# A change to a kernel

A Trainium2 kernel in Tile for eight cores. Each change is traced through the code before it is run; then its result is given, and at the end why.

## The reference

~~~python
import numpy as np
import jax
import jax.numpy as jnp
def _softmax(x, axis=-1):
    return jax.nn.softmax(x, axis=axis)
def _gelu(x):
    return jax.nn.gelu(x, approximate=True)
def _silu(x):
    return jax.nn.silu(x)
def _sigmoid(x):
    return jax.nn.sigmoid(x)
def _layernorm(x, axis=-1, eps=1e-05):
    m = jnp.mean(x, axis=axis, keepdims=True)
    v = jnp.var(x, axis=axis, keepdims=True)
    return (x - m) / jnp.sqrt(v + eps)
def _scatter_add(tgt, idx, src, axis=0):
    return tgt.at[idx].add(src)
def _segment_sum(src, seg, n):
    return jax.ops.segment_sum(src, seg, n)
kernel_name = 'mk_seq_preln_d1_jaxref_r4_a3904e'
def setup_float32(seed: int=0):
    np.random.seed(seed)
    _w = jnp.asarray
    def _L0_attn_setup():
        import jax, jax.numpy as jnp
        from jax import lax
        import numpy as np
        B, S, D = (4, 512, 256)
        D_INNER, D_STATE, D_CONV = (512, 16, 4)
        def silu(v):
            return v * jax.nn.sigmoid(v)
        key = jax.random.key(0)
        ks = jax.random.split(key, 7)
        return {'x': jax.random.normal(ks[0], (B, S, D), jnp.float32), 'w_in': jax.random.normal(ks[1], (D, 2 * D_INNER), jnp.float32) * 0.02, 'conv_w': jax.random.normal(ks[2], (D_INNER, 1, D_CONV), jnp.float32) * 0.1, 'conv_b': jax.random.normal(ks[3], (D_INNER,), jnp.float32) * 0.01, 'w_B': jax.random.normal(ks[4], (D_INNER, D_STATE), jnp.float32) * 0.02, 'w_C': jax.random.normal(ks[5], (D_STATE, D_INNER), jnp.float32) * 0.02, 'w_out': jax.random.normal(ks[6], (D_INNER, D), jnp.float32) * 0.02}
    _L0_attn_in = _L0_attn_setup()
    def _L0_ffn_setup():
        import jax, jax.numpy as jnp
        import numpy as np
        TOP_K = 2
        key = jax.random.key(0)
        ks = jax.random.split(key, 6)
        B, S, D, E = (8, 1024, 256, 8)
        s = 1.0 / np.sqrt(D)
        return {'x': jax.random.normal(ks[0], (B, S, D), dtype=jnp.float32), 'Wr': jax.random.normal(ks[1], (D, E), dtype=jnp.float32) * s, 'br': jnp.zeros((E,), dtype=jnp.float32), 'W1': jax.random.normal(ks[2], (E, D, D), dtype=jnp.float32) * s, 'b1': jnp.zeros((E, D), dtype=jnp.float32), 'W2': jax.random.normal(ks[3], (E, D, D), dtype=jnp.float32) * s, 'b2': jnp.zeros((E, D), dtype=jnp.float32)}
    _L0_ffn_in = _L0_ffn_setup()
    _d = {'L0_attn_x': _L0_attn_in['x'], 'L0_attn_w_in': _L0_attn_in['w_in'], 'L0_attn_conv_w': _L0_attn_in['conv_w'], 'L0_attn_conv_b': _L0_attn_in['conv_b'], 'L0_attn_w_B': _L0_attn_in['w_B'], 'L0_attn_w_C': _L0_attn_in['w_C'], 'L0_attn_w_out': _L0_attn_in['w_out'], 'L0_ffn_Wr': _L0_ffn_in['Wr'], 'L0_ffn_br': _L0_ffn_in['br'], 'L0_ffn_W1': _L0_ffn_in['W1'], 'L0_ffn_b1': _L0_ffn_in['b1'], 'L0_ffn_W2': _L0_ffn_in['W2'], 'L0_ffn_b2': _L0_ffn_in['b2']}
    _x0 = _d['L0_attn_x']
    _d['L0_attn_x'] = jax.random.normal(jax.random.fold_in(jax.random.key(0), 1), (8, 1024, 256), dtype=_x0.dtype)
    del _x0
    return _d
def reference_float32(L0_attn_x, L0_attn_w_in, L0_attn_conv_w, L0_attn_conv_b, L0_attn_w_B, L0_attn_w_C, L0_attn_w_out, L0_ffn_Wr, L0_ffn_br, L0_ffn_W1, L0_ffn_b1, L0_ffn_W2, L0_ffn_b2):
    def _L0_attn_ref(x, w_in, conv_w, conv_b, w_B, w_C, w_out):
        import jax, jax.numpy as jnp
        from jax import lax
        import numpy as np
        B, S, D = (4, 512, 256)
        D_INNER, D_STATE, D_CONV = (512, 16, 4)
        def silu(v):
            return v * jax.nn.sigmoid(v)
        d_inner = conv_w.shape[0]
        d_conv = conv_w.shape[2]
        xz = x @ w_in
        xp, z = jnp.split(xz, 2, axis=-1)
        xc = lax.conv_general_dilated(xp.transpose(0, 2, 1), conv_w, window_strides=(1,), padding=[(d_conv - 1, 0)], dimension_numbers=('NCH', 'OIH', 'NCH'), feature_group_count=d_inner)
        xc = (xc + conv_b[None, :, None]).transpose(0, 2, 1)
        xc = silu(xc)
        h0 = jnp.zeros((xc.shape[0], w_B.shape[1]), xc.dtype)
        def step(h, xt):
            h = h * 0.9 + 0.1 * (xt @ w_B)
            return (h, h @ w_C)
        _, ys = lax.scan(step, h0, xc.transpose(1, 0, 2))
        y = ys.transpose(1, 0, 2) * silu(z)
        return y @ w_out
    def _L0_ffn_ref(x, Wr, br, W1, b1, W2, b2):
        import jax, jax.numpy as jnp
        import numpy as np
        TOP_K = 2
        k = TOP_K
        scores0 = x[:, 0, :] @ Wr + br
        _, idx = jax.lax.top_k(scores0, k)
        W1g, b1g = (W1[idx], b1[idx])
        W2g, b2g = (W2[idx], b2[idx])
        h = jnp.einsum('bsd,bkde->bkse', x, W1g) + b1g[:, :, None, :]
        h = jax.nn.gelu(h, approximate=False)
        o = jnp.einsum('bkse,bkef->bksf', h, W2g) + b2g[:, :, None, :]
        return jnp.sum(o, axis=1) / k
    x = L0_attn_x
    x = x + _L0_attn_ref(_layernorm(x, axis=-1), L0_attn_w_in, L0_attn_conv_w, L0_attn_conv_b, L0_attn_w_B, L0_attn_w_C, L0_attn_w_out)
    x = x + _L0_ffn_ref(_layernorm(x, axis=-1), L0_ffn_Wr, L0_ffn_br, L0_ffn_W1, L0_ffn_b1, L0_ffn_W2, L0_ffn_b2)
    return x
_drawn_inputs = setup_float32
def setup_float32(seed=0):
    import zlib
    import numpy as np
    out = dict(_drawn_inputs(seed))
    spreads = {'L0_ffn_br': (0.0, 0.1), 'L0_ffn_b1': (0.0, 0.8), 'L0_ffn_b2': (0.0, 2.0)}
    factors = {'L0_attn_w_in': 8.0,
     'L0_attn_conv_w': 8.0,
     'L0_attn_conv_b': 8.0,
     'L0_attn_w_B': 8.0,
     'L0_attn_w_C': 8.0,
     'L0_attn_w_out': 8.0,
     'L0_ffn_Wr': 3.65,
     'L0_ffn_W1': 3.131,
     'L0_ffn_W2': 2.772}
    for name, (base, spread) in spreads.items():
        noise = np.random.default_rng([zlib.crc32(name.encode()), seed]).standard_normal(out[name].shape)
        drawn = base * np.exp(spread * noise) if base else spread * noise
        out[name] = jnp.asarray(drawn.astype(out[name].dtype))
    for name, factor in factors.items():
        out[name] = (out[name] * factor).astype(out[name].dtype)
    return out
def setup_inputs():
    return {k: jnp.asarray(v).astype(jnp.bfloat16) for k, v in setup_float32(0).items()}
def reference(**inputs):
    out = reference_float32(**{k: v.astype(jnp.float32) for k, v in inputs.items()})
    return jax.tree.map(lambda v: v.astype(jnp.bfloat16), out)
~~~

## The kernel

This version passes the check below.

~~~python
import numpy as np
import concourse.bass as bass
from concourse import mybir
from concourse.libnrt import (
    PhysicalAddress,
    get_dma_mask_from_physical,
    logical_to_physical_core_id,
)
F32 = mybir.dt.float32
BF = mybir.dt.bfloat16
U32 = mybir.dt.uint32
ALU = mybir.AluOpType
ACT = mybir.ActivationFunctionType
ENG = mybir.EngineType
S, D, DI, NS, NE = 1024, 256, 512, 16, 8
EPS = 1e-5
def input_shard_spec():
    return {"L0_attn_x": (("core_a", "core_b", "hbm"), None, None)}
def kernel(tc, ins, outs):
    nc = tc.nc
    x, w_in = ins["L0_attn_x"], ins["L0_attn_w_in"]
    conv_w, conv_b = ins["L0_attn_conv_w"], ins["L0_attn_conv_b"]
    w_B, w_C, w_out = ins["L0_attn_w_B"], ins["L0_attn_w_C"], ins["L0_attn_w_out"]
    Wr, br = ins["L0_ffn_Wr"], ins["L0_ffn_br"]
    W1, b1, W2, b2 = (ins["L0_ffn_" + n] for n in ("W1", "b1", "W2", "b2"))
    out = outs[0]
    ident_d = nc.inline_tensor(
        np.concatenate([np.eye(128), np.tile(np.eye(32), (4, 1))], axis=1).astype(np.float32),
        name="ident_tbl",
    )
    with (
        tc.tile_pool(name="const", bufs=1) as cp,
        tc.tile_pool(name="work", bufs=1) as wp,
        tc.tile_pool(name="small", bufs=2) as sp,
        tc.tile_pool(name="ps", bufs=8, space=bass.MemoryType.PSUM) as pp,
    ):
        def psum(dt=F32, n=512):
            return pp.tile([128, n], dt, name="ps", tag="ps")
        xs = [cp.tile([128, 2, D], BF, name=f"x{g}") for g in range(4)]
        xv = x[0].rearrange("(g p j) d -> g p j d", g=4, p=128)
        wi = cp.tile([128, 2, 2 * DI], BF, name="wi")
        wiv = w_in.rearrange("(k p) n -> p k n", p=128)
        nc.sync.dma_start(out=xs[0][:], in_=xv[0])
        nc.scalar.dma_start(out=xs[1][:], in_=xv[1])
        nc.sync.dma_start(out=wi[:, :, 0:DI], in_=wiv[:, :, 0:DI])
        nc.scalar.dma_start(out=wi[:, :, DI:], in_=wiv[:, :, DI:])
        nc.sync.dma_start(out=xs[2][:], in_=xv[2])
        nc.sync.dma_start(out=xs[3][:], in_=xv[3])
        ident_f = cp.tile([128, 160], F32, name="ident_f")
        nc.gpsimd.dma_start(out=ident_f[:], in_=ident_d[:])
        cw = cp.tile([128, 4, 4], BF, name="cw")
        nc.gpsimd.dma_start(out=cw[:], in_=conv_w.rearrange("(m p) o k -> p m (o k)", p=128))
        cb = cp.tile([128, 4], BF, name="cb")
        wB = cp.tile([128, 4, 32], BF, name="wB")
        nc.vector.memset(wB[:], 0.0)
        for m in range(4):
            ps_ = slice(32 * m, 32 * m + 32)
            nc.gpsimd.dma_start(
                out=cb[ps_, :],
                in_=conv_b[128 * m : 128 * m + 128].rearrange("(g i) -> i g", g=4),
                allow_slow_non_contiguous=True,
            )
            nc.gpsimd.dma_start(
                out=wB[ps_, :, 0:NS],
                in_=w_B[128 * m : 128 * m + 128, :].rearrange("(g i) s -> i g s", g=4),
            )
        wC = cp.tile([128, DI], BF, name="wC")
        nc.vector.memset(wC[:], 0.0)
        for q in range(4):
            nc.sync.dma_start(out=wC[32 * q : 32 * q + NS, :], in_=w_C[:, :])
        wo = cp.tile([128, 4, D], BF, name="wo")
        nc.sync.dma_start(out=wo[:], in_=w_out.rearrange("(m p) d -> p m d", p=128))
        wr = cp.tile([128, 2, NE], BF, name="wr")
        nc.sync.dma_start(out=wr[:], in_=Wr.rearrange("(k p) e -> p k e", p=128))
        brs = cp.tile([1, NE], BF, name="brs")
        nc.sync.dma_start(out=brs[:], in_=br[None, :])
        ident = cp.tile([128, 128], BF, name="ident")
        nc.vector.tensor_copy(ident[:], ident_f[:, 0:128])
        m32 = cp.tile([128, 32], BF, name="m32")
        nc.vector.tensor_copy(m32[:], ident_f[:, 128:160])
        cwf = cp.tile([128, 4, 4], F32, name="cwf")
        nc.vector.tensor_copy(cwf[:], cw[:])
        cbf = cp.tile([128, 4], F32, name="cbf")
        nc.vector.tensor_copy(cbf[:], cb[:])
        dg = cp.tile([128, 16, 32], BF, name="dg")
        for i in range(16):
            nc.vector.tensor_scalar(
                out=dg[:, i, :], in0=m32[:], scalar1=cwf[:, i // 4, i % 4 : i % 4 + 1],
                scalar2=None, op0=ALU.mult,
            )
        nhalf = cp.tile([128, 2], F32, name="nhalf")
        nc.vector.memset(nhalf[:], -0.5)
        decay = cp.tile([128, 512], F32, name="decay")
        nc.vector.memset(decay[:], 0.9)
        xnT = wp.tile([128, 2, S], BF, name="xnT")
        x1nT = wp.tile([128, 2, S], BF, name="x1nT")
        xpT = wp.tile([128, 4, S + 3], BF, name="xpT")
        nc.vector.memset(xpT[:, :, 0:3], 0.0)
        h = [wp.tile([128, 512], BF, name=f"h{i}") for i in range(2)]
        x1 = [wp.tile([128, 2, D], BF, name=f"x1_{g}") for g in range(4)]
        x1b = [wp.tile([128, 2, D], BF, name=f"x1b_{g}") for g in range(4)]
        w1s = wp.tile([128, 2, 2, D], BF, name="w1s")
        w2s = wp.tile([128, 2, 2, D], BF, name="w2s")
        b1s = wp.tile([128, 2, 2], BF, name="b1s")
        b2s = wp.tile([128, 2, D], BF, name="b2s")
        b2h = wp.tile([128, D], F32, name="b2h")
        mine = [wp.tile([128, 2, D], BF, name=f"mine{g}") for g in range(4)]
        recv = [wp.tile([128, 8, 2 * D], BF, name=f"recv{g}") for g in range(4)]
        def layernorm_T(src, dst, g):
            st = sp.tile([128, 2, 6], F32, name="st")
            mv = sp.tile([128, 2, 2], F32, name="mv")
            for j in range(2):
                nc.vector.bn_stats(out=st[:, j, :], in_=src[:, j, :])
            for j in range(2):
                nc.vector.bn_aggr(out=mv[:, j, :], in_=st[:, j, :])
            ve = sp.tile([128, 2], F32, name="ve")
            nc.vector.tensor_scalar(out=ve[:], in0=mv[:, :, 1], scalar1=EPS, scalar2=None, op0=ALU.add)
            rs = sp.tile([128, 2], F32, name="rs")
            nc.gpsimd.tensor_tensor(out=rs[:], in0=ve[:], in1=nhalf[:], op=ALU.pow)
            xn = sp.tile([128, 2, D], BF, name="xn")
            for j in range(2):
                nc.vector.tensor_scalar(
                    out=xn[:, j, :], in0=src[:, j, :], scalar1=mv[:, j, 0:1],
                    scalar2=rs[:, j : j + 1], op0=ALU.subtract, op1=ALU.mult,
                )
            pt = psum(BF, 1024)
            ptv = pt[:, 0:512].rearrange("p (k j c) -> p k j c", k=2, j=2)
            for j in range(2):
                for k in range(2):
                    nc.tensor.transpose(ptv[:, k, j, :], xn[:, j, 128 * k : 128 * k + 128], ident[:])
            for k in range(2):
                nc.vector.tensor_copy(
                    dst[:, k, 256 * g : 256 * g + 256].rearrange("p (c j) -> p c j", j=2),
                    ptv[:, k].rearrange("p j c -> p c j"),
                )
        def stage1(hf):
            for g in (2 * hf, 2 * hf + 1):
                layernorm_T(xs[g], xnT, g)
            t0 = 512 * hf
            sz = sp.tile([128, 4, 512], BF, name="sz")
            for m in range(4):
                ps = psum()
                for k in range(2):
                    nc.tensor.matmul(ps[:], wi[:, k, 128 * m : 128 * m + 128],
                                     xnT[:, k, t0 : t0 + 512], start=k == 0, stop=k == 1)
                nc.vector.tensor_copy(xpT[:, m, 3 + t0 : 3 + t0 + 512], ps[:])
            for m in range(4):
                ps = psum()
                for k in range(2):
                    nc.tensor.matmul(ps[:], wi[:, k, DI + 128 * m : DI + 128 * m + 128],
                                     xnT[:, k, t0 : t0 + 512], start=k == 0, stop=k == 1)
                nc.scalar.activation(sz[:, m, :], ps[:], ACT.Silu)
            cps = [psum() for _ in range(4)]
            for kk in range(4):
                for g in range(4):
                    for m in range(4):
                        r = slice(32 * g, 32 * g + 32)
                        nc.tensor.matmul(
                            cps[g][32 * m : 32 * m + 32, :], dg[r, 4 * m + kk, :],
                            xpT[r, m, t0 + kk : t0 + kk + 512], start=kk == 0, stop=kk == 3,
                        )
            xc = sp.tile([128, 4, 512], BF, name="xc")
            for g in range(4):
                nc.scalar.activation(xc[:, g, :], cps[g][:], ACT.Silu, bias=cbf[:, g : g + 1])
            ups = psum()
            for g in range(4):
                nc.tensor.matmul(ups[32 * g : 32 * g + 32, :], wB[:, g, :], xc[:, g, :], start=True, stop=True)
            nc.vector.tensor_tensor_scan(
                out=h[hf][:], data0=decay[:], data1=ups[:],
                initial=0.0 if hf == 0 else h[0][:, 511:512], op0=ALU.mult, op1=ALU.add,
            )
            yT = sp.tile([128, 4, 512], BF, name="yT")
            for m in range(4):
                ps = psum()
                nc.tensor.matmul(ps[:], wC[:, 128 * m : 128 * m + 128], h[hf][:], start=True, stop=True)
                nc.vector.scalar_tensor_tensor(
                    out=yT[:, m, :], in0=ps[:], scalar=0.1, in1=sz[:, m, :], op0=ALU.mult, op1=ALU.mult
                )
            for g in (2 * hf, 2 * hf + 1):
                ps = psum()
                for j in range(2):
                    for m in range(4):
                        yv = yT[:, m, 256 * (g % 2) : 256 * (g % 2) + 256].rearrange("p (c j) -> p j c", j=2)
                        nc.tensor.matmul(ps[:, 256 * j : 256 * j + 256], yv[:, j, :], wo[:, m, :],
                                         start=m == 0, stop=m == 3)
                nc.vector.tensor_tensor(
                    out=x1[g][:].rearrange("p j d -> p (j d)"), in0=ps[:],
                    in1=xs[g][:].rearrange("p j d -> p (j d)"), op=ALU.add,
                )
                layernorm_T(x1[g], x1nT, g)
        def route():
            ps = psum()
            for k in range(2):
                nc.tensor.matmul(ps[0:1, 0:NE], x1nT[:, k, 0:1], wr[:, k, :], start=k == 0, stop=k == 1)
            sc = sp.tile([1, NE], F32, name="sc")
            nc.vector.tensor_tensor(out=sc[:], in0=ps[0:1, 0:NE], in1=brs[:], op=ALU.add)
            mx = sp.tile([1, 8], F32, name="mx")
            ix = sp.tile([1, 8], U32, name="ix")
            nc.vector.max_with_indices(mx[:], ix[:], sc[:])
            for e in range(2):
                r = nc.sync.value_load(ix[0:1, e : e + 1], min_val=0, max_val=NE - 1)
                nc.sync.dma_start(out=w1s[:, e], in_=W1[bass.ds(r, 1)].rearrange("o (k p) n -> p (o k) n", p=128))
                nc.sync.dma_start(out=b1s[:, e], in_=b1[bass.ds(r, 1)].rearrange("o (m p) -> p (o m)", p=128),
                                  allow_slow_non_contiguous=True)
            for e in range(2):
                r = nc.gpsimd.value_load(ix[0:1, e : e + 1], min_val=0, max_val=NE - 1)
                nc.gpsimd.dma_start(out=w2s[:, e], in_=W2[bass.ds(r, 1)].rearrange("o (k p) n -> p (o k) n", p=128))
                nc.gpsimd.dma_start(out=b2s[:, e], in_=b2[bass.ds(r, 1)].to_broadcast([128, D]))
            nc.vector.tensor_tensor(out=b2h[:], in0=b2s[:, 0], in1=b2s[:, 1], op=ALU.add)
            nc.vector.tensor_scalar(out=b2h[:], in0=b2h[:], scalar1=0.5, scalar2=None, op0=ALU.mult)
        def stage2(hf, tcc):
            t0 = 512 * hf
            hT = sp.tile([128, 2, 2, 512], BF, name="hT")
            b1f = sp.tile([128, 2, 2], F32, name="b1f")
            nc.vector.tensor_copy(b1f[:], b1s[:])
            for e in range(2):
                for m in range(2):
                    ps = psum()
                    for k in range(2):
                        nc.tensor.matmul(ps[:], w1s[:, e, k, 128 * m : 128 * m + 128],
                                         x1nT[:, k, t0 : t0 + 512], start=k == 0, stop=k == 1)
                    nc.scalar.activation(hT[:, e, m, :], ps[:], ACT.Gelu, bias=b1f[:, e, m : m + 1])
            for g in (2 * hf, 2 * hf + 1):
                for j in range(2):
                    nc.gpsimd.tensor_tensor(out=x1b[g][:, j, :], in0=x1[g][:, j, :], in1=b2h[:], op=ALU.add)
                ps = psum()
                for j in range(2):
                    for e in range(2):
                        for k in range(2):
                            hv = hT[:, e, k, 256 * (g % 2) : 256 * (g % 2) + 256].rearrange("p (c j) -> p j c", j=2)
                            nc.tensor.matmul(ps[:, 256 * j : 256 * j + 256], hv[:, j, :], w2s[:, e, k, :],
                                             start=(e, k) == (0, 0), stop=(e, k) == (1, 1))
                nc.vector.scalar_tensor_tensor(
                    out=mine[g][:].rearrange("p j d -> p (j d)"), in0=ps[:], scalar=0.5,
                    in1=x1b[g][:].rearrange("p j d -> p (j d)"), op0=ALU.mult, op1=ALU.add,
                )
                send(g, tcc)
        ov = out.rearrange("b (g p j) d -> g p b (j d)", g=4, p=128)
        def send(g, tcc):
            mv_ = mine[g][:].rearrange("p j d -> p (j d)")
            for arm in tc.SwitchCoreId([ENG.Pool, ENG.SP], n=128):
                rank = arm.logical % 8
                root = logical_to_physical_core_id(arm.logical - rank, arm.node_id_4)
                pa = PhysicalAddress.from_phys(root, node_id=arm.pa.node_id)
                if rank:
                    tcc.remote_dma(
                        recv[g][:, rank, :], mv_, remote_sem=tcc.sems[g],
                        pid=pa.pnc, routing_id=pa.rid,
                        dma_engine_mask=get_dma_mask_from_physical(arm.pa.phys, root),
                    )
                else:
                    tcc.wait_entry_barrier(synchronizes=[])
                    total = 0
                    for r in range(1, 8):
                        src = logical_to_physical_core_id(arm.logical + r, arm.node_id_4)
                        total += get_dma_mask_from_physical(src, root).bit_count()
                    tcc.wait_inc(tcc.sems[g], total, acquire=[recv[g][:]])
                    nc.sync.dma_start(out=ov[g][:, 0, :], in_=mv_)
                    nc.sync.dma_start(out=ov[g][:, 1:8, :], in_=recv[g][:, 1:8, :])
        stage1(0)
        route()
        stage1(1)
        with tc.collective(replica_groups=[list(range(8))], shared_outs=[r[:] for r in recv], sems=4) as tcc:
            stage2(0, tcc)
            stage2(1, tcc)
~~~

## The check

Each version is built for the chip and then run in the instruction-level simulator with its race detector on. The run must end, and the outputs must be finite and agree with the reference within bounds. A version can fail by a data race, a semaphore race, a deadlock, NaN or inf, wrong values, a read of memory that it has not written, or a refusal by the build. The simulator fills memory that was never written with NaN and refuses most reads of bytes that still belong to an earlier tile. Tile gives a tile its slot at its first write; tiles of one tag take their slots in the order in which the code first writes them, while other ready work may be reordered; a deadlock over slots is found when the kernel is built.

## Change 1, to the kernel above

~~~diff
--- before.py
+++ after.py
@@ -1,4 +1,3 @@
-import numpy as np
 import concourse.bass as bass
 from concourse import mybir
 from concourse.libnrt import (
@@ -6,14 +5,19 @@
     get_dma_mask_from_physical,
     logical_to_physical_core_id,
 )
+from concourse.masks import make_identity
 F32 = mybir.dt.float32
+I32 = mybir.dt.int32
 BF = mybir.dt.bfloat16
 U32 = mybir.dt.uint32
 ALU = mybir.AluOpType
 ACT = mybir.ActivationFunctionType
+AX = mybir.AxisListType
 ENG = mybir.EngineType
 S, D, DI, NS, NE = 1024, 256, 512, 16, 8
 EPS = 1e-5
+RSQRT_SEED = 0x5F3759DF
+CHUNKS = [(0, 1), (2, 3)]
 def input_shard_spec():
     return {"L0_attn_x": (("core_a", "core_b", "hbm"), None, None)}
 def kernel(tc, ins, outs):
@@ -24,174 +28,234 @@
     Wr, br = ins["L0_ffn_Wr"], ins["L0_ffn_br"]
     W1, b1, W2, b2 = (ins["L0_ffn_" + n] for n in ("W1", "b1", "W2", "b2"))
     out = outs[0]
-    ident_d = nc.inline_tensor(
-        np.concatenate([np.eye(128), np.tile(np.eye(32), (4, 1))], axis=1).astype(np.float32),
-        name="ident_tbl",
-    )
+    chunk_of = {g: c for c, gs in enumerate(CHUNKS) for g in gs}
+    NC = len(CHUNKS)
+    width = [256 * len(gs) for gs in CHUNKS]
     with (
         tc.tile_pool(name="const", bufs=1) as cp,
-        tc.tile_pool(name="work", bufs=1) as wp,
-        tc.tile_pool(name="small", bufs=2) as sp,
+        tc.tile_pool(name="small", bufs=4) as sp,
         tc.tile_pool(name="ps", bufs=8, space=bass.MemoryType.PSUM) as pp,
     ):
         def psum(dt=F32, n=512):
             return pp.tile([128, n], dt, name="ps", tag="ps")
-        xs = [cp.tile([128, 2, D], BF, name=f"x{g}") for g in range(4)]
+        def ctile(shape, dt, name):
+            return cp.tile(shape, dt, name=name)
+        recv = [ctile([128, 8, 2 * D], BF, f"recv{g}") for g in range(4)]
+        xs = [ctile([128, 2, D], BF, f"x{g}") for g in range(4)]
+        wi = [ctile([128, 2, DI], BF, f"wi{i}") for i in range(2)]
+        cw = ctile([128, 4, 4], BF, "cw")
+        cb16 = ctile([16, 32], BF, "cb16")
+        wB = ctile([128, 4, 32], BF, "wB")
+        wC = ctile([128, DI], BF, "wC")
+        wo = ctile([128, 4, D], BF, "wo")
+        wr = ctile([128, 2, NE], BF, "wr")
+        brs = ctile([1, NE], BF, "brs")
+        ident = ctile([128, 128], BF, "ident")
+        m32 = ctile([128, 32], BF, "m32")
+        cbf = ctile([128, 4], F32, "cbf")
+        dg = ctile([128, 16, 32], BF, "dg")
+        nhalf = ctile([128, 2], F32, "nhalf")
+        decay = ctile([128, 512], F32, "decay")
+        warm = ctile([128, 512], BF, "warm")
+        ones = ctile([128, 128], BF, "ones")
+        xnT = [ctile([128, 2, w], BF, f"xnT{c}") for c, w in enumerate(width)]
+        x1nT = [ctile([128, 2, w], BF, f"x1nT{c}") for c, w in enumerate(width)]
+        xpT = [[ctile([128, w + 3], BF, f"xpT{c}_{m}") for m in range(4)] for c, w in enumerate(width)]
+        sz = [[ctile([128, w], BF, f"sz{c}_{m}") for m in range(4)] for c, w in enumerate(width)]
+        xc = [[ctile([128, w], BF, f"xc{c}_{m}") for m in range(4)] for c, w in enumerate(width)]
+        yT = [[ctile([128, 256], BF, f"yT{g}_{m}") for m in range(4)] for g in range(4)]
+        hT = [[ctile([128, w], BF, f"hT{c}_{i}") for i in range(4)] for c, w in enumerate(width)]
+        h = [ctile([128, w], BF, f"h{c}") for c, w in enumerate(width)]
+        x1 = [ctile([128, 2, D], BF, f"x1_{g}") for g in range(4)]
+        mine = [ctile([128, 2, D], BF, f"mine{g}") for g in range(4)]
+        w1s = [ctile([128, 2, D], BF, f"w1s{e}") for e in range(2)]
+        w2s = [ctile([128, 2, D], BF, f"w2s{e}") for e in range(2)]
+        b12 = ctile([128, 2 * D], BF, "b12")
+        b1f = ctile([128, 2, 2], F32, "b1f")
+        st = [ctile([128, 2, 6], F32, f"st{i}") for i in range(8)]
+        mv = [ctile([128, 2, 2], F32, f"mv{i}") for i in range(8)]
+        rs = [ctile([128, 2], F32, f"rs{i}") for i in range(8)]
+        xn = [ctile([128, 2, D], BF, f"xn{i}") for i in range(8)]
+        cps, sbank, ups = {}, {}, {}
         xv = x[0].rearrange("(g p j) d -> g p j d", g=4, p=128)
-        wi = cp.tile([128, 2, 2 * DI], BF, name="wi")
         wiv = w_in.rearrange("(k p) n -> p k n", p=128)
-        nc.sync.dma_start(out=xs[0][:], in_=xv[0])
-        nc.scalar.dma_start(out=xs[1][:], in_=xv[1])
-        nc.sync.dma_start(out=wi[:, :, 0:DI], in_=wiv[:, :, 0:DI])
-        nc.scalar.dma_start(out=wi[:, :, DI:], in_=wiv[:, :, DI:])
-        nc.sync.dma_start(out=xs[2][:], in_=xv[2])
-        nc.sync.dma_start(out=xs[3][:], in_=xv[3])
-        ident_f = cp.tile([128, 160], F32, name="ident_f")
-        nc.gpsimd.dma_start(out=ident_f[:], in_=ident_d[:])
-        cw = cp.tile([128, 4, 4], BF, name="cw")
-        nc.gpsimd.dma_start(out=cw[:], in_=conv_w.rearrange("(m p) o k -> p m (o k)", p=128))
-        cb = cp.tile([128, 4], BF, name="cb")
-        wB = cp.tile([128, 4, 32], BF, name="wB")
-        nc.vector.memset(wB[:], 0.0)
-        for m in range(4):
-            ps_ = slice(32 * m, 32 * m + 32)
-            nc.gpsimd.dma_start(
-                out=cb[ps_, :],
-                in_=conv_b[128 * m : 128 * m + 128].rearrange("(g i) -> i g", g=4),
-                allow_slow_non_contiguous=True,
+        def loads():
+            nc.sync.dma_start(out=xs[0][:], in_=xv[0])
+            nc.scalar.dma_start(out=xs[1][:], in_=xv[1])
+            nc.sync.dma_start(out=wi[0][:], in_=wiv[:, :, 0:DI])
+            nc.scalar.dma_start(out=wi[1][:], in_=wiv[:, :, DI:])
+            nc.sync.dma_start(out=cw[:], in_=conv_w.rearrange("(m p) o k -> p m (o k)", p=128))
+            nc.sync.dma_start(out=xs[2][:], in_=xv[2])
+            nc.sync.dma_start(out=xs[3][:], in_=xv[3])
+            nc.sync.dma_start(out=cb16[:], in_=conv_b.rearrange("(r i) -> r i", i=32))
+            for m in range(4):
+                nc.sync.dma_start(
+                    out=wB[32 * m : 32 * m + 32, :, 0:NS],
+                    in_=w_B[128 * m : 128 * m + 128, :].rearrange("(g i) s -> i g s", g=4),
+                )
+            for q in range(4):
+                nc.sync.dma_start(out=wC[32 * q : 32 * q + NS, :], in_=w_C[:, :])
+            nc.sync.dma_start(out=wo[:], in_=w_out.rearrange("(m p) d -> p m d", p=128))
+            nc.sync.dma_start(out=wr[:], in_=Wr.rearrange("(k p) e -> p k e", p=128))
+            nc.sync.dma_start(out=brs[:], in_=br[None, :])
+        def setup():
+            nc.vector.memset(warm[:], 0.0)
+            nc.vector.memset(wB[:], 0.0)
+            nc.vector.memset(nhalf[:], -0.5)
+            nc.vector.memset(wC[:], 0.0)
+            nc.vector.memset(decay[:], 0.9)
+            nc.vector.memset(ones[:], 1.0)
+            nc.vector.memset(b12[:], 0.0)
+            make_identity(nc, ident[:])
+            for m in range(4):
+                nc.vector.memset(xpT[0][m][:, 0:3], 0.0)
+            with nc.allow_low_precision("0/1 mask"):
+                nc.vector.tensor_reduce(
+                    out=m32[:], in_=ident[:].rearrange("p (q c) -> p c q", q=4), axis=AX.X, op=ALU.add
+                )
+        def warmup(n):
+            ps = psum()
+            for _ in range(n):
+                nc.tensor.matmul(ps[:], warm[:, 0:128], warm[:], start=True, stop=True)
+        def diag():
+            nc.gpsimd.tensor_tensor(
+                out=dg[:], in0=m32[:].unsqueeze(1).to_broadcast([128, 16, 32]),
+                in1=cw[:].rearrange("p m k -> p (m k)").unsqueeze(2).to_broadcast([128, 16, 32]),
+                op=ALU.mult,
             )
-            nc.gpsimd.dma_start(
-                out=wB[ps_, :, 0:NS],
-                in_=w_B[128 * m : 128 * m + 128, :].rearrange("(g i) s -> i g s", g=4),
-            )
-        wC = cp.tile([128, DI], BF, name="wC")
-        nc.vector.memset(wC[:], 0.0)
-        for q in range(4):
-            nc.sync.dma_start(out=wC[32 * q : 32 * q + NS, :], in_=w_C[:, :])
-        wo = cp.tile([128, 4, D], BF, name="wo")
-        nc.sync.dma_start(out=wo[:], in_=w_out.rearrange("(m p) d -> p m d", p=128))
-        wr = cp.tile([128, 2, NE], BF, name="wr")
-        nc.sync.dma_start(out=wr[:], in_=Wr.rearrange("(k p) e -> p k e", p=128))
-        brs = cp.tile([1, NE], BF, name="brs")
-        nc.sync.dma_start(out=brs[:], in_=br[None, :])
-        ident = cp.tile([128, 128], BF, name="ident")
-        nc.vector.tensor_copy(ident[:], ident_f[:, 0:128])
-        m32 = cp.tile([128, 32], BF, name="m32")
-        nc.vector.tensor_copy(m32[:], ident_f[:, 128:160])
-        cwf = cp.tile([128, 4, 4], F32, name="cwf")
-        nc.vector.tensor_copy(cwf[:], cw[:])
-        cbf = cp.tile([128, 4], F32, name="cbf")
-        nc.vector.tensor_copy(cbf[:], cb[:])
-        dg = cp.tile([128, 16, 32], BF, name="dg")
-        for i in range(16):
-            nc.vector.tensor_scalar(
-                out=dg[:, i, :], in0=m32[:], scalar1=cwf[:, i // 4, i % 4 : i % 4 + 1],
-                scalar2=None, op0=ALU.mult,
-            )
-        nhalf = cp.tile([128, 2], F32, name="nhalf")
-        nc.vector.memset(nhalf[:], -0.5)
-        decay = cp.tile([128, 512], F32, name="decay")
-        nc.vector.memset(decay[:], 0.9)
-        xnT = wp.tile([128, 2, S], BF, name="xnT")
-        x1nT = wp.tile([128, 2, S], BF, name="x1nT")
-        xpT = wp.tile([128, 4, S + 3], BF, name="xpT")
-        nc.vector.memset(xpT[:, :, 0:3], 0.0)
-        h = [wp.tile([128, 512], BF, name=f"h{i}") for i in range(2)]
-        x1 = [wp.tile([128, 2, D], BF, name=f"x1_{g}") for g in range(4)]
-        x1b = [wp.tile([128, 2, D], BF, name=f"x1b_{g}") for g in range(4)]
-        w1s = wp.tile([128, 2, 2, D], BF, name="w1s")
-        w2s = wp.tile([128, 2, 2, D], BF, name="w2s")
-        b1s = wp.tile([128, 2, 2], BF, name="b1s")
-        b2s = wp.tile([128, 2, D], BF, name="b2s")
-        b2h = wp.tile([128, D], F32, name="b2h")
-        mine = [wp.tile([128, 2, D], BF, name=f"mine{g}") for g in range(4)]
-        recv = [wp.tile([128, 8, 2 * D], BF, name=f"recv{g}") for g in range(4)]
-        def layernorm_T(src, dst, g):
-            st = sp.tile([128, 2, 6], F32, name="st")
-            mv = sp.tile([128, 2, 2], F32, name="mv")
-            for j in range(2):
-                nc.vector.bn_stats(out=st[:, j, :], in_=src[:, j, :])
-            for j in range(2):
-                nc.vector.bn_aggr(out=mv[:, j, :], in_=st[:, j, :])
+        def conv_bias():
+            ps = psum()
+            for m in range(4):
+                nc.tensor.matmul(ps[32 * m : 32 * m + 32, 0:4], cb16[:, :], ident[0:16, 4 * m : 4 * m + 4],
+                                 start=True, stop=True)
+            nc.vector.tensor_copy(cbf[:], ps[:, 0:4])
+        def ln_stats(src, i):
+            for j in range(2):
+                nc.vector.bn_stats(out=st[i][:, j, :], in_=src[:, j, :])
+            for j in range(2):
+                nc.vector.bn_aggr(out=mv[i][:, j, :], in_=st[i][:, j, :])
+        def rstd_pool(i):
             ve = sp.tile([128, 2], F32, name="ve")
-            nc.vector.tensor_scalar(out=ve[:], in0=mv[:, :, 1], scalar1=EPS, scalar2=None, op0=ALU.add)
-            rs = sp.tile([128, 2], F32, name="rs")
-            nc.gpsimd.tensor_tensor(out=rs[:], in0=ve[:], in1=nhalf[:], op=ALU.pow)
-            xn = sp.tile([128, 2, D], BF, name="xn")
+            nc.vector.tensor_scalar(out=ve[:], in0=mv[i][:, :, 1], scalar1=EPS, scalar2=None, op0=ALU.add)
+            nc.gpsimd.tensor_tensor(out=rs[i][:], in0=ve[:], in1=nhalf[:], op=ALU.pow)
+        def rstd_newton(i):
+            ve = sp.tile([128, 2], F32, name="ve")
+            t = sp.tile([128, 2], F32, name="nt")
+            y = rs[i]
+            nc.vector.tensor_scalar(out=ve[:], in0=mv[i][:, :, 1], scalar1=EPS, scalar2=None, op0=ALU.add)
+            nc.vector.tensor_scalar(out=t[:].bitcast(I32), in0=ve[:].bitcast(I32), scalar1=1, scalar2=None,
+                                    op0=ALU.logical_shift_right)
+            nc.vector.tensor_scalar(out=y[:].bitcast(I32), in0=t[:].bitcast(I32), scalar1=-1,
+                                    scalar2=RSQRT_SEED, op0=ALU.mult, op1=ALU.add)
+            for _ in range(3):
+                nc.vector.scalar_tensor_tensor(out=t[:], in0=y[:], scalar=-0.5, in1=y[:], op0=ALU.mult, op1=ALU.mult)
+                nc.vector.tensor_tensor(out=t[:], in0=t[:], in1=ve[:], op=ALU.mult)
+                nc.vector.scalar_tensor_tensor(out=y[:], in0=t[:], scalar=1.5, in1=y[:], op0=ALU.add, op1=ALU.mult)
+        def ln_apply(src, i):
             for j in range(2):
                 nc.vector.tensor_scalar(
-                    out=xn[:, j, :], in0=src[:, j, :], scalar1=mv[:, j, 0:1],
-                    scalar2=rs[:, j : j + 1], op0=ALU.subtract, op1=ALU.mult,
-                )
-            pt = psum(BF, 1024)
-            ptv = pt[:, 0:512].rearrange("p (k j c) -> p k j c", k=2, j=2)
-            for j in range(2):
-                for k in range(2):
-                    nc.tensor.transpose(ptv[:, k, j, :], xn[:, j, 128 * k : 128 * k + 128], ident[:])
+                    out=xn[i][:, j, :], in0=src[:, j, :], scalar1=mv[i][:, j, 0:1],
+                    scalar2=rs[i][:, j : j + 1], op0=ALU.subtract, op1=ALU.mult,
+                )
+        def ln_apply_pool(src, i):
+            nmr = sp.tile([128, 2], F32, name="nmr")
+            nc.vector.scalar_tensor_tensor(out=nmr[:], in0=mv[i][:, :, 0], scalar=-1.0, in1=rs[i][:],
+                                           op0=ALU.mult, op1=ALU.mult)
+            for j in range(2):
+                nc.gpsimd.tensor_scalar(
+                    out=xn[i][:, j, :], in0=src[:, j, :], scalar1=rs[i][:, j : j + 1],
+                    scalar2=nmr[:, j : j + 1], op0=ALU.mult, op1=ALU.add,
+                )
+        def transposes(dst, g, i, engines):
+            off = 256 * CHUNKS[chunk_of[g]].index(g)
             for k in range(2):
-                nc.vector.tensor_copy(
-                    dst[:, k, 256 * g : 256 * g + 256].rearrange("p (c j) -> p c j", j=2),
-                    ptv[:, k].rearrange("p j c -> p c j"),
-                )
-        def stage1(hf):
-            for g in (2 * hf, 2 * hf + 1):
-                layernorm_T(xs[g], xnT, g)
-            t0 = 512 * hf
-            sz = sp.tile([128, 4, 512], BF, name="sz")
+                pt = psum(BF, 1024)
+                for j in range(2):
+                    nc.tensor.transpose(pt[:, 128 * j : 128 * j + 128], xn[i][:, j, 128 * k : 128 * k + 128], ident[:])
+                d_ = dst[chunk_of[g]][:, k, off : off + 256].rearrange("p (c j) -> p c j", j=2)
+                s_ = pt[:, 0:256].rearrange("p (j c) -> p c j", j=2)
+                if engines[k] == "v":
+                    nc.vector.tensor_copy(d_, s_)
+                else:
+                    nc.scalar.copy(d_, s_)
+        def xp(c, engines):
+            w = width[c]
             for m in range(4):
                 ps = psum()
                 for k in range(2):
-                    nc.tensor.matmul(ps[:], wi[:, k, 128 * m : 128 * m + 128],
-                                     xnT[:, k, t0 : t0 + 512], start=k == 0, stop=k == 1)
-                nc.vector.tensor_copy(xpT[:, m, 3 + t0 : 3 + t0 + 512], ps[:])
+                    nc.tensor.matmul(ps[:, 0:w], wi[0][:, k, 128 * m : 128 * m + 128], xnT[c][:, k, :],
+                                     start=k == 0, stop=k == 1)
+                if c:
+                    nc.gpsimd.tensor_copy(xpT[c][m][:, 0:3], xpT[c - 1][m][:, width[c - 1] : width[c - 1] + 3])
+                if engines[m] == "v":
+                    nc.vector.tensor_copy(xpT[c][m][:, 3 : 3 + w], ps[:, 0:w])
+                else:
+                    nc.scalar.copy(xpT[c][m][:, 3 : 3 + w], ps[:, 0:w])
+        def zz(c):
+            w = width[c]
             for m in range(4):
                 ps = psum()
                 for k in range(2):
-                    nc.tensor.matmul(ps[:], wi[:, k, DI + 128 * m : DI + 128 * m + 128],
-                                     xnT[:, k, t0 : t0 + 512], start=k == 0, stop=k == 1)
-                nc.scalar.activation(sz[:, m, :], ps[:], ACT.Silu)
-            cps = [psum() for _ in range(4)]
+                    nc.tensor.matmul(ps[:, 0:w], wi[1][:, k, 128 * m : 128 * m + 128], xnT[c][:, k, :],
+                                     start=k == 0, stop=k == 1)
+                nc.scalar.activation(sz[c][m][:], ps[:, 0:w], ACT.Silu)
+        def conv(c):
+            w = width[c]
+            cps[c] = [psum() for _ in range(4)]
             for kk in range(4):
                 for g in range(4):
                     for m in range(4):
                         r = slice(32 * g, 32 * g + 32)
                         nc.tensor.matmul(
-                            cps[g][32 * m : 32 * m + 32, :], dg[r, 4 * m + kk, :],
-                            xpT[r, m, t0 + kk : t0 + kk + 512], start=kk == 0, stop=kk == 3,
+                            cps[c][g][32 * m : 32 * m + 32, 0:w], dg[r, 4 * m + kk, :],
+                            xpT[c][m][r, kk : kk + w], start=kk == 0, stop=kk == 3,
                         )
-            xc = sp.tile([128, 4, 512], BF, name="xc")
+        def xc_silu(c):
+            w = width[c]
             for g in range(4):
-                nc.scalar.activation(xc[:, g, :], cps[g][:], ACT.Silu, bias=cbf[:, g : g + 1])
-            ups = psum()
+                nc.scalar.activation(xc[c][g][:], cps[c][g][:, 0:w], ACT.Silu, bias=cbf[:, g : g + 1])
+        def bmm(c):
+            w = width[c]
+            ups[c] = psum()
             for g in range(4):
-                nc.tensor.matmul(ups[32 * g : 32 * g + 32, :], wB[:, g, :], xc[:, g, :], start=True, stop=True)
+                nc.tensor.matmul(ups[c][32 * g : 32 * g + 32, 0:w], wB[:, g, :], xc[c][g][:], start=True, stop=True)
+        def scan(c):
+            w = width[c]
             nc.vector.tensor_tensor_scan(
-                out=h[hf][:], data0=decay[:], data1=ups[:],
-                initial=0.0 if hf == 0 else h[0][:, 511:512], op0=ALU.mult, op1=ALU.add,
+                out=h[c][:], data0=decay[:, 0:w], data1=ups[c][:, 0:w],
+                initial=h[c - 1][:, width[c - 1] - 1 : width[c - 1]] if c else 0.0, op0=ALU.mult, op1=ALU.add,
             )
-            yT = sp.tile([128, 4, 512], BF, name="yT")
-            for m in range(4):
-                ps = psum()
-                nc.tensor.matmul(ps[:], wC[:, 128 * m : 128 * m + 128], h[hf][:], start=True, stop=True)
+        def cmm(c):
+            w = width[c]
+            sbank[c] = [psum() for _ in range(4)]
+            for m in range(4):
+                nc.tensor.matmul(sbank[c][m][:, 0:w], wC[:, 128 * m : 128 * m + 128], h[c][:], start=True, stop=True)
+        def gate(c, g):
+            off = 256 * CHUNKS[c].index(g)
+            for m in range(4):
                 nc.vector.scalar_tensor_tensor(
-                    out=yT[:, m, :], in0=ps[:], scalar=0.1, in1=sz[:, m, :], op0=ALU.mult, op1=ALU.mult
-                )
-            for g in (2 * hf, 2 * hf + 1):
-                ps = psum()
-                for j in range(2):
-                    for m in range(4):
-                        yv = yT[:, m, 256 * (g % 2) : 256 * (g % 2) + 256].rearrange("p (c j) -> p j c", j=2)
-                        nc.tensor.matmul(ps[:, 256 * j : 256 * j + 256], yv[:, j, :], wo[:, m, :],
-                                         start=m == 0, stop=m == 3)
-                nc.vector.tensor_tensor(
-                    out=x1[g][:].rearrange("p j d -> p (j d)"), in0=ps[:],
-                    in1=xs[g][:].rearrange("p j d -> p (j d)"), op=ALU.add,
-                )
-                layernorm_T(x1[g], x1nT, g)
+                    out=yT[g][m][:], in0=sbank[c][m][:, off : off + 256], scalar=0.1,
+                    in1=sz[c][m][:, off : off + 256], op0=ALU.mult, op1=ALU.mult,
+                )
+        def outp(g):
+            ps = psum()
+            for j in range(2):
+                for m in range(4):
+                    yv = yT[g][m][:].rearrange("p (c j) -> p j c", j=2)
+                    nc.tensor.matmul(ps[:, 256 * j : 256 * j + 256], yv[:, j, :], wo[:, m, :],
+                                     start=m == 0, stop=m == 3)
+            nc.vector.tensor_tensor(
+                out=x1[g][:].rearrange("p j d -> p (j d)"), in0=ps[:],
+                in1=xs[g][:].rearrange("p j d -> p (j d)"), op=ALU.add,
+            )
+        def ln2(g):
+            ln_stats(x1[g], 4 + g)
+            rstd_pool(4 + g)
+            ln_apply(x1[g], 4 + g)
         def route():
             ps = psum()
             for k in range(2):
-                nc.tensor.matmul(ps[0:1, 0:NE], x1nT[:, k, 0:1], wr[:, k, :], start=k == 0, stop=k == 1)
+                nc.tensor.matmul(ps[0:1, 0:NE], x1nT[0][:, k, 0:1], wr[:, k, :], start=k == 0, stop=k == 1)
             sc = sp.tile([1, NE], F32, name="sc")
             nc.vector.tensor_tensor(out=sc[:], in0=ps[0:1, 0:NE], in1=brs[:], op=ALU.add)
             mx = sp.tile([1, 8], F32, name="mx")
@@ -199,67 +263,122 @@
             nc.vector.max_with_indices(mx[:], ix[:], sc[:])
             for e in range(2):
                 r = nc.sync.value_load(ix[0:1, e : e + 1], min_val=0, max_val=NE - 1)
-                nc.sync.dma_start(out=w1s[:, e], in_=W1[bass.ds(r, 1)].rearrange("o (k p) n -> p (o k) n", p=128))
-                nc.sync.dma_start(out=b1s[:, e], in_=b1[bass.ds(r, 1)].rearrange("o (m p) -> p (o m)", p=128),
-                                  allow_slow_non_contiguous=True)
+                nc.sync.dma_start(out=w1s[e][:], in_=W1[bass.ds(r, 1)].rearrange("o (k p) n -> p (o k) n", p=128))
+                nc.sync.dma_start(out=b12[e : e + 1, 0:D], in_=b1[bass.ds(r, 1)])
             for e in range(2):
                 r = nc.gpsimd.value_load(ix[0:1, e : e + 1], min_val=0, max_val=NE - 1)
-                nc.gpsimd.dma_start(out=w2s[:, e], in_=W2[bass.ds(r, 1)].rearrange("o (k p) n -> p (o k) n", p=128))
-                nc.gpsimd.dma_start(out=b2s[:, e], in_=b2[bass.ds(r, 1)].to_broadcast([128, D]))
-            nc.vector.tensor_tensor(out=b2h[:], in0=b2s[:, 0], in1=b2s[:, 1], op=ALU.add)
-            nc.vector.tensor_scalar(out=b2h[:], in0=b2h[:], scalar1=0.5, scalar2=None, op0=ALU.mult)
-        def stage2(hf, tcc):
-            t0 = 512 * hf
-            hT = sp.tile([128, 2, 2, 512], BF, name="hT")
-            b1f = sp.tile([128, 2, 2], F32, name="b1f")
-            nc.vector.tensor_copy(b1f[:], b1s[:])
+                nc.gpsimd.dma_start(out=w2s[e][:], in_=W2[bass.ds(r, 1)].rearrange("o (k p) n -> p (o k) n", p=128))
+                nc.gpsimd.dma_start(out=b12[e : e + 1, D:], in_=b2[bass.ds(r, 1)])
+        def b1_bias():
+            ps = psum()
+            for m in range(2):
+                nc.tensor.matmul(ps[:, 2 * m : 2 * m + 2], b12[:, 128 * m : 128 * m + 128], ident[:, 0:2],
+                                 start=True, stop=True)
+            nc.vector.tensor_copy(b1f[:].rearrange("p m e -> p (m e)"), ps[:, 0:4])
+        def ffn1(c):
+            w = width[c]
             for e in range(2):
                 for m in range(2):
                     ps = psum()
                     for k in range(2):
-                        nc.tensor.matmul(ps[:], w1s[:, e, k, 128 * m : 128 * m + 128],
-                                         x1nT[:, k, t0 : t0 + 512], start=k == 0, stop=k == 1)
-                    nc.scalar.activation(hT[:, e, m, :], ps[:], ACT.Gelu, bias=b1f[:, e, m : m + 1])
-            for g in (2 * hf, 2 * hf + 1):
-                for j in range(2):
-                    nc.gpsimd.tensor_tensor(out=x1b[g][:, j, :], in0=x1[g][:, j, :], in1=b2h[:], op=ALU.add)
-                ps = psum()
-                for j in range(2):
-                    for e in range(2):
-                        for k in range(2):
-                            hv = hT[:, e, k, 256 * (g % 2) : 256 * (g % 2) + 256].rearrange("p (c j) -> p j c", j=2)
-                            nc.tensor.matmul(ps[:, 256 * j : 256 * j + 256], hv[:, j, :], w2s[:, e, k, :],
-                                             start=(e, k) == (0, 0), stop=(e, k) == (1, 1))
-                nc.vector.scalar_tensor_tensor(
-                    out=mine[g][:].rearrange("p j d -> p (j d)"), in0=ps[:], scalar=0.5,
-                    in1=x1b[g][:].rearrange("p j d -> p (j d)"), op0=ALU.mult, op1=ALU.add,
-                )
-                send(g, tcc)
+                        nc.tensor.matmul(ps[:, 0:w], w1s[e][:, k, 128 * m : 128 * m + 128], x1nT[c][:, k, :],
+                                         start=k == 0, stop=k == 1)
+                    nc.scalar.activation(hT[c][2 * e + m][:], ps[:, 0:w], ACT.Gelu, bias=b1f[:, m, e : e + 1])
+        def ffn2(g):
+            c = chunk_of[g]
+            off = 256 * CHUNKS[c].index(g)
+            ps = psum()
+            for j in range(2):
+                nc.tensor.matmul(ps[:, 256 * j : 256 * j + 256], ones[:], b12[:, D:], start=True, stop=False)
+                for e in range(2):
+                    for k in range(2):
+                        hv = hT[c][2 * e + k][:, off : off + 256].rearrange("p (c j) -> p j c", j=2)
+                        nc.tensor.matmul(ps[:, 256 * j : 256 * j + 256], hv[:, j, :], w2s[e][:, k, :],
+                                         start=False, stop=(e, k) == (1, 1))
+            nc.vector.scalar_tensor_tensor(
+                out=mine[g][:].rearrange("p j d -> p (j d)"), in0=ps[:], scalar=0.5,
+                in1=x1[g][:].rearrange("p j d -> p (j d)"), op0=ALU.mult, op1=ALU.add,
+            )
         ov = out.rearrange("b (g p j) d -> g p b (j d)", g=4, p=128)
-        def send(g, tcc):
-            mv_ = mine[g][:].rearrange("p j d -> p (j d)")
+        def send(gs, tcc):
             for arm in tc.SwitchCoreId([ENG.Pool, ENG.SP], n=128):
                 rank = arm.logical % 8
                 root = logical_to_physical_core_id(arm.logical - rank, arm.node_id_4)
                 pa = PhysicalAddress.from_phys(root, node_id=arm.pa.node_id)
-                if rank:
-                    tcc.remote_dma(
-                        recv[g][:, rank, :], mv_, remote_sem=tcc.sems[g],
-                        pid=pa.pnc, routing_id=pa.rid,
-                        dma_engine_mask=get_dma_mask_from_physical(arm.pa.phys, root),
-                    )
-                else:
+                if not rank:
                     tcc.wait_entry_barrier(synchronizes=[])
-                    total = 0
-                    for r in range(1, 8):
-                        src = logical_to_physical_core_id(arm.logical + r, arm.node_id_4)
-                        total += get_dma_mask_from_physical(src, root).bit_count()
-                    tcc.wait_inc(tcc.sems[g], total, acquire=[recv[g][:]])
-                    nc.sync.dma_start(out=ov[g][:, 0, :], in_=mv_)
-                    nc.sync.dma_start(out=ov[g][:, 1:8, :], in_=recv[g][:, 1:8, :])
-        stage1(0)
-        route()
-        stage1(1)
+                for g in gs:
+                    mv_ = mine[g][:].rearrange("p j d -> p (j d)")
+                    if rank:
+                        tcc.remote_dma(
+                            recv[g][:, rank, :], mv_, remote_sem=tcc.sems[g],
+                            pid=pa.pnc, routing_id=pa.rid,
+                            dma_engine_mask=get_dma_mask_from_physical(arm.pa.phys, root),
+                        )
+                    else:
+                        total = 0
+                        for r in range(1, 8):
+                            src = logical_to_physical_core_id(arm.logical + r, arm.node_id_4)
+                            total += get_dma_mask_from_physical(src, root).bit_count()
+                        tcc.wait_inc(tcc.sems[g], total, acquire=[recv[g][:]])
+                        nc.sync.dma_start(out=ov[g][:, 0, :], in_=mv_)
+                        nc.sync.dma_start(out=ov[g][:, 1:8, :], in_=recv[g][:, 1:8, :])
         with tc.collective(replica_groups=[list(range(8))], shared_outs=[r[:] for r in recv], sems=4) as tcc:
-            stage2(0, tcc)
-            stage2(1, tcc)
+            with tc.manual_schedule(engines={ENG.PE, ENG.DVE, ENG.Activation, ENG.Pool, ENG.SP}):
+                loads()
+                setup()
+                warmup(10)
+                for g in (0, 1):
+                    ln_stats(xs[g], g)
+                    rstd_pool(g)
+                for g in (0, 1):
+                    ln_apply(xs[g], g)
+                    transposes(xnT, g, g, "va")
+                diag()
+                conv_bias()
+                xp(0, "avav")
+                for g in (2, 3):
+                    ln_stats(xs[g], g)
+                    rstd_pool(g)
+                zz(0)
+                for g in (2, 3):
+                    ln_apply_pool(xs[g], g)
+                conv(0)
+                for g in (2, 3):
+                    transposes(xnT, g, g, "vv")
+                xc_silu(0)
+                xp(1, "vvvv")
+                bmm(0)
+                scan(0)
+                zz(1)
+                cmm(0)
+                gate(0, 0)
+                gate(0, 1)
+                conv(1)
+                outp(0)
+                ln2(0)
+                outp(1)
+                transposes(x1nT, 0, 4, "vv")
+                route()
+                xc_silu(1)
+                bmm(1)
+                scan(1)
+                ln2(1)
+                transposes(x1nT, 1, 5, "vv")
+                cmm(1)
+                gate(1, 2)
+                gate(1, 3)
+                b1_bias()
+                ffn1(0)
+                outp(2)
+                ln2(2)
+                ffn2(0)
+                outp(3)
+                ffn2(1)
+                transposes(x1nT, 2, 6, "va")
+                ln2(3)
+                transposes(x1nT, 3, 7, "va")
+                ffn1(1)
+                ffn2(2)
+                ffn2(3)
+                send((0, 1, 2, 3), tcc)
~~~

### Trace

1. The hunks in the diff's order.
   - Header: drops numpy, adds `make_identity`, `I32`, `AX`, `RSQRT_SEED` and `CHUNKS = [(0, 1), (2, 3)]`, so `width = [512, 512]`.
   - Pools: `work` goes, `small` has 4 bufs, tag `ps` keeps 8 PSUM banks. Most tiles become separate `const` tiles.
   - `loads()` holds the DMAs, now into `wi[0]`, `wi[1]`, `cb16`, and into parts of `wB` and `wC`.
   - `setup()` holds the memsets of `warm`, `wB`, `nhalf`, `wC`, `decay`, `ones`, `b12`, the identity, `xpT[0][m][:, 0:3]` and `m32`.
   - `warmup`, `diag`, `conv_bias` are new. The layernorm splits into `ln_stats`, `rstd_pool`, `ln_apply`, `ln_apply_pool`, `transposes`; `rstd_newton` is defined.
   - `stage1` splits into `xp`, `zz`, `conv`, `xc_silu`, `bmm`, `scan`, `cmm`, `gate`, `outp`, `ln2`.
   - `route` loads biases into `b12`; `b1_bias`, `ffn1`, `ffn2` replace `stage2`; `send` takes four groups in one switch.
   - The tail puts the call list under `tc.manual_schedule`, inside the collective.

2. Identity and mask. `m32` sums `ident` viewed as `"p (q c) -> p c q"` over q. Row p has its one at column p, which is c = p % 32, so m32[p, p % 32] = 1. Row 0 gives c = 0, row 37 gives c = 5, row 127 gives c = 31. That equals the old tiled table. The bf16 sum of one 1 and three 0s is exact, and the reduction is inside `allow_low_precision`.

3. `diag`: out[p, i, c] = m32[p, c] * cw[p, i], with i = 4m + kk after `"p m k -> p (m k)"`. Conv reads `dg[r, 4 * m + kk, :]`, the same index. All operands are SBUF, legal for Pool. Closed.

4. `conv_bias`: for m = 0, lhsT is `cb16` (16 rows, 32 columns) and rhs is `ident[0:16, 0:4]`. Output row i, column g is cb16[g, i] = conv_b[32g + i]. For m = 3 it is cb16[12 + g, i] = conv_b[384 + 32g + i], on partitions 96 to 127. The removed loads put conv_b[128m + 32g + i] at the same place. Could four `start=True` matmuls clear one another in the bank? The Trainium skill's PSUM page makes the cleared region the bank times the written 32-partition quadrants, and the four use different quadrants with no accumulation. Closed.

5. Who writes `wB` and `wC` before the first read, and in what order? The removed code was `nc.vector.memset(wB[:], 0.0)` followed by the four DMAs into `wB[ps_, :, 0:NS]`, and likewise memset then DMA for `wC`. The new writes are `out=wB[32 * m : 32 * m + 32, :, 0:NS]` and `out=wC[32 * q : 32 * q + NS, :]` in `loads()`, and `nc.vector.memset(wB[:], 0.0)` and `nc.vector.memset(wC[:], 0.0)` in `setup()`.
   The call list begins `loads()` and then `setup()`. So the traced order is DMA, then a memset of the full tile. Tile tracks write-after-write from the trace, so each memset waits for the DMAs it overlaps rather than preceding them. No later line writes `wB` or `wC` again. After setup, all 4 x 32 columns of `wB` and all 512 columns of `wC` are 0.0.

6. Could the memset run early enough that the DMA lands last? That would need the write-after-write edge reversed. The trace puts the memset second, and a manual schedule keeps the written order per engine; the edge between SP's DMA and DVE's memset makes the memset last. Neither a race nor an unwritten read arises.

7. Consequences. `bmm(0)`: `ups[0]` = wB^T xc = 0 on all four quadrants. `scan(0)`: h = 0.9 * 0 + 0, zero at columns 0, 255 and 511. `scan(1)` starts from h[0][:, 511:512] = 0 and stays zero. `cmm` multiplies the zero `wC` by zero h, `gate` gives yT = 0, `outp` gives ps = 0, so `x1[g]` = xs[g]. The whole attention branch disappears. The setup multiplies `w_in`, `w_B`, `w_C` and `w_out` by 8 each, so the branch is not negligible; the routing scores and FFN inputs change as well. Everything stays finite, since `ve` is a variance plus EPS.

8. Do other memsets have the same order problem? `b12` is memset in `setup()` and loaded later in `route()`, the right order. `xpT[0][m][:, 0:3]` does not overlap `xp(0)`'s `3 : 3 + w`. `warm`, `ones`, `nhalf` and `decay` have no DMA. Only `wB` and `wC` are affected.

9. PSUM slots. At `conv(1)` four `cps` banks stay live until `xc_silu(1)`. Between come outp 1, outp 1, transposes 2, route 1: five tiles against four free banks. Does the fifth stall for ever? `outp(0)`'s tile is last read by the x1 add, traced before route, so a slot comes free. Even a slot taken from `cps[1][0]` would wait only on ACT's `xc_silu(1)`, which needs conv matmuls already ahead on PE. At `cmm(0)` four banks are live until the two gates, traced before `conv(1)`. No cycle is seen.

10. Carry columns: `xpT[1][m][:, 0:3]` copies `xpT[0][m][:, 512:515]`, the last three of 515 columns, written in `xp(0)`. Values t = 509 to 511 match the old shared tile. Closed.

11. `b1_bias`: b12 rows 0 and 1 hold b1, rows 2 to 127 are zero, so `ident[:, 0:2]` selects column e for output p; b1f[p, m, e] is what `ffn1` reads. In `ffn2`, `ones` times `b12[:, D:]` sums the two b2 rows into every partition, then `scalar=0.5` halves it. For j = 1 `start=True` clears the bank's bits after j = 0 has finished its group, and the j = 1 matmuls write only columns 256 to 511, so the first half is not accumulated again. Closed.

12. `send`: the root waits for the entry barrier once, then on `tcc.sems[0]` to `sems[3]` with separate totals and separate `recv[g]`. Each peer sends `mine[g]` into `recv[g][:, rank, :]`, and root reads slots 1 to 7. How a switch inside a manual schedule is built is not visible, so nothing rests on it.

13. Weighing: the zeroing of `wB` and `wC` holds on every schedule that respects the traced order; slot pressure and the switch are only possible concerns. The forecast is finite output with the attention branch missing, hence wrong values.

Verdict before the run: it gives wrong values (chance of passing: 4 in 100).

### Result

The version gave wrong values.

~~~text
AssertionError: relative error 1.008040e+00 > 2e-2
assert 1.0080400898765507 < 0.02
~~~

## Trying a fix

Step 5 found it: the calls `loads()` then `setup()` zero `wB` and `wC` after their DMAs. The relative error of 1.008 against 0.02 fits the missing attention branch. Both memsets must precede the DMAs; swapping the two calls orders both pairs.

~~~diff
--- before.py
+++ after.py
@@ -326,6 +326,6 @@
         with tc.collective(replica_groups=[list(range(8))], shared_outs=[r[:] for r in recv], sems=4) as tcc:
             with tc.manual_schedule(engines={ENG.PE, ENG.DVE, ENG.Activation, ENG.Pool, ENG.SP}):
+                setup()
                 loads()
-                setup()
                 warmup(10)
                 for g in (0, 1):
~~~

Each DMA into `wB` or `wC` now follows the full memset, so weights stay in their slices and zeros in the padding. `setup()` reads only `ident`, which it writes itself, so no wait on `loads()` and no cycle arises. PSUM use is unchanged, since neither function takes a `ps` tile. The remaining risk is a second numerical fault hidden by the missing branch; steps 2 to 4 and 10 to 12 found none, so a pass is likely. Chance of passing: 93 in 100.

The patched version passed the check.

The pass confirms that the order of the two calls was the whole fault under this check; the patched version was not run on a chip. The patch cures the fault and keeps the regrouping. The DMAs into `wB` and `wC` wait for their memsets again, as in the first kernel. Moving just those two memsets to the top of `loads()` would give both pairs the same order (not run).

## Why change 1 failed

The rule is that of two ordered writes to the same bytes the later one stays, and Tile takes that order from the order of the code. In the first kernel each memset of `wB` and `wC` stood above its DMAs, which protected the loaded slices. The ordering is correct synchronisation of the wrong program, so a chip would compute the same wrong values (not run).

The trace in hindsight. The forecast was right, and by the real cause. Step 5 decided it by listing the writers of `wB` and `wC` in call order, and step 7 carried the zeros to `x1[g]`. The count in step 9, "five tiles against four free banks", holds: `outp(0)` takes 1, `outp(1)` 1, `transposes(x1nT, 0, 4, "vv")` 2 and `route()` 1. The pass of the patched version, which keeps every other line, settles for this check the doubts over slots in step 9 and over the switch in step 12, which rested on builder behaviour not printed.

To carry over. When loads and memsets are regrouped into helper functions, list for each tile with overlapping writes, such as one zeroed whole and loaded in part, which write the new call order puts last on the shared bytes.
